# A change to a kernel

A Trainium2 kernel in raw Bass. Each change is traced through the code before it is run; then its result is given, and at the end why.

## The inputs

From the reference program:

~~~python
kernel_name = 'mk_seq_preln_d2_jaxref_r8_31c526'
~~~

The reference program's inputs, by name, type and shape:

~~~text
L0_attn_x: float32 [2, 1024, 128]
L0_attn_Wq: float32 [128, 128]
L0_attn_bq: float32 [128]
L0_attn_Wk: float32 [128, 128]
L0_attn_bk: float32 [128]
L0_attn_Wv: float32 [128, 128]
L0_attn_bv: float32 [128]
L0_attn_Wo: float32 [128, 128]
L0_attn_bo: float32 [128]
L0_ffn_w_gate: float32 [352, 128]
L0_ffn_w_up: float32 [352, 128]
L0_ffn_w_down: float32 [128, 352]
L1_attn_log_A: float32 [128, 32]
L1_attn_B_w: float32 [32, 128]
L1_attn_B_b: float32 [32]
L1_attn_C_w: float32 [32, 128]
L1_attn_C_b: float32 [32]
L1_attn_D_skip: float32 [128]
L1_attn_dt_w: float32 [128, 128]
L1_attn_dt_b: float32 [128]
L1_ffn_gate_w: float32 [128, 8]
L1_ffn_w1: float32 [8, 128, 512]
L1_ffn_b1: float32 [8, 512]
L1_ffn_w2: float32 [8, 512, 128]
L1_ffn_b2: float32 [8, 128]
~~~

## The kernel

This version passes the check below. Parts that the changes do not touch are left out, as marked.

~~~python
from contextlib import ExitStack
import numpy as np
import concourse.bass as bass
from concourse import mybir
F32 = mybir.dt.float32
BF16 = mybir.dt.bfloat16
F32R = mybir.dt.float32r
ALU = mybir.AluOpType
ACT = mybir.ActivationFunctionType
AX = mybir.AxisListType
P = 128
BATCH = 2
SEQ = 1024
TOKENS = BATCH * SEQ
D = 128
TILES = TOKENS // P
BANK = 512
CHUNKS = TOKENS // BANK
EPS = 1e-5
HEADS = 16
HD = D // HEADS
QUAD = 4
PASSES = BATCH * HEADS // QUAD
QC = QUAD * HD
KT = SEQ // P
PARTS = 3
PROD = PARTS * PARTS * HD
ROWS = 96
ATT_SCALE = 1.0 / float(np.sqrt(np.float32(HD)))
VW = 16
STEPS = 2 * KT
MAX_TILES = 2
SETS = 3
MIDS = [0.25, 0.75, 1.25, 1.75, 2.5, 3.5, 5.0]
HELPED = 3
JUMPS = [0.5, 0.5, 0.5, 0.5, 1.0, 1.0, 2.0]
FFN = 352
PEEL = 8
RING = 4
QB = 16
NSTATE = 32
EXPERTS = 8
HIDDEN = 512
HT = HIDDEN // P
UNITS = 2 * CHUNKS
WF = 6 * D + FFN
QMAX = 4 * FFN
def build_kernel(nc, i, out):
    ctx = ExitStack()
    def sb(name, shape, dt=F32):
        return ctx.enter_context(nc.sbuf_tensor(name, shape, dt))
    def sem(name):
        return ctx.enter_context(nc.semaphore(name))
    with ctx:
        ps = ctx.enter_context(nc.psum_tensor("ps", [P, 8, BANK], F32))
# ... lines 56 to 73 left out
        sel_b = sb("sel_b", [P, NSTATE], BF16)
# ... lines 75 to 82 left out
        def sb(name, shape, dt=F32):
            return phase.enter_context(nc.sbuf_tensor(name, shape, dt))
# ... lines 85 to 112 left out
        fs = sb("fs", [P, 2, QMAX], BF16)
        fg = sb("fg", [P, 4, QMAX], BF16)
        fg_high = sb("fg_high", [P, 2, 3, QMAX], BF16)
        fblk = sb("fblk", [P, 2, 3, QMAX // QB])
        silu = sb("silu", [P, 2, FFN])
        hid = sb("hid", [P, 2, 4 * FFN])
        hid_q = sb("hid_q", [P, 2, 4 * FFN])
        hid_t = sb("hid_t", [P, 3, BANK])
        phase.close()
        abar = sb("abar", [P, RING, SEQ])
        dbx = sb("dbx", [P, RING, SEQ])
        hst = sb("hst", [P, RING, SEQ])
        cbr = sb("cbr", [P, RING, SEQ])
        hc = sb("hc", [P, RING, SEQ])
        ln_u = sb("ln_u", [P, SEQ])
        a_neg = sb("a_neg", [P, NSTATE])
        dt = sb("dt", [P, TOKENS])
        dtx = sb("dtx", [P, TOKENS])
        zt = sb("zt", [P, TOKENS])
        bc32 = sb("bc32", [P, 2, TOKENS])
        bcp = sb("bcp", [P, 2, TOKENS], BF16)
        phase.close()
        w12 = [t[:, 0:2 * HIDDEN].rearrange("p (m c) -> p m c", c=HIDDEN) for t in (wf, wfq)]
        w12_h = sb("w12_h", [P, 2, 2, HIDDEN], F32R)
        w12_l = sb("w12_l", [P, 2, 2, HIDDEN], F32R)
# ... lines 138 to 154 left out
        q_dram = nc.dram_tensor("q_dram", (PASSES, 2, PARTS, QC, BANK), BF16, kind="Internal").ap()
        k_dram = nc.dram_tensor("k_dram", (PASSES, 2, PARTS, QC, BANK), BF16, kind="Internal").ap()
        o_dram = nc.dram_tensor("o_dram", (PASSES, P, SEQ), F32, kind="Internal").ap()
        c_dram = nc.dram_tensor("c_dram", (EXPERTS, TOKENS), F32, kind="Internal").ap()
        r_dram = nc.dram_tensor("r_dram", (BATCH, HEADS, SEQ), F32, kind="Internal").ap()
# ... lines 160 to 232 left out
        s_dt = sem("s_dt")
        s_bp = sem("s_bp")
        s_bp2 = sem("s_bp2")
        s_bp3 = [sem(f"s_bp3_{n}") for n in range(2)]
        s_rest3 = [sem(f"s_rest3_{n}") for n in range(2)]
        s_bc = sem("s_bc")
        s_a = sem("s_a")
        s_abar = sem("s_abar")
        s_bb = sem("s_bb")
        s_cb = sem("s_cb")
        s_dbx = sem("s_dbx")
        s_scan = sem("s_scan")
        s_cs = sem("s_cs")
        s_hc = sem("s_hc")
        s_y3 = sem("s_y3")
        s_yt = sem("s_yt")
        s_selb = sem("s_selb")
        s_lgps = sem("s_lgps")
        s_diff = sem("s_diff")
        s_ediff = sem("s_ediff")
        s_comb = sem("s_comb")
        s_combt_ps = sem("s_combt_ps")
        s_combt = sem("s_combt")
        s_b2 = sem("s_b2")
        s_l1 = sem("s_l1")
# ... lines 258 to 275 left out
        def dve_step(ins):
            count["dve"] += 1
            ins.then_inc(s_v1, 1)
            nc.vector.wait_ge(s_v1, count["dve"])
        def pool_step(ins):
            count["pool"] += 1
            ins.then_inc(s_p1, 1)
            nc.gpsimd.wait_ge(s_p1, count["pool"])
        def bc(ap2, n):
            return ap2.unsqueeze(2).to_broadcast([ap2.shape[0], ap2.shape[1], n])
        def norm_dve_a(k, h):
            a, b = h * TILES // 2, (h + 1) * TILES // 2
            dve_step(nc.vector.tensor_reduce(stat[:, 0, a:b], x[:, a:b, :], AX.X, ALU.add))
            dve_step(nc.vector.tensor_scalar(stat[:, 1, a:b], stat[:, 0, a:b], 1.0 / D, None, ALU.mult))
            if k:
                nc.vector.wait_ge(s_turned, 4 * k)
            nc.vector.tensor_tensor(xc[:, a:b, :], x[:, a:b, :], bc(stat[:, 1, a:b], D),
                                    ALU.subtract).then_inc(s_centred, 1)
        def norm_dve_var(k, h):
            a, b = h * TILES // 2, (h + 1) * TILES // 2
            nc.vector.wait_ge(s_squared, 2 * k + h + 1)
            nc.vector.tensor_reduce(stat[:, 2, a:b], sq[:, a:b, :], AX.X, ALU.add).then_inc(s_var, 1)
        def norm_dve_scale(k, h):
            a, b = h * TILES // 2, (h + 1) * TILES // 2
            u = 2 * k + h
            nc.vector.wait_ge(s_rstd, u + 1)
            nc.vector.wait_ge(s_centred, u + 1)
            nc.vector.tensor_tensor(xc[:, a:b, :], xc[:, a:b, :], bc(stat[:, 3, a:b], D),
                                    ALU.mult).then_inc(s_normed, 1)
        def norm_dve_b(k, h):
            norm_dve_var(k, h)
            norm_dve_scale(k, h)
        def norm_act(k, h):
            a, b = h * TILES // 2, (h + 1) * TILES // 2
            u = 2 * k + h
            nc.scalar.wait_ge(s_centred, u + 1)
            if k:
                nc.scalar.wait_ge(s_var, u - 1)
            if k == 2:
                nc.scalar.wait_ge(s_turned, 8)
            nc.scalar.activation(sq[:, a:b, :], xc[:, a:b, :], ACT.Square).then_inc(s_squared, 1)
        def norm_pool(k, h):
            a, b = h * TILES // 2, (h + 1) * TILES // 2
            u = 2 * k + h
            nc.gpsimd.wait_ge(s_var, u + 1)
            if k:
                nc.gpsimd.wait_ge(s_normed, u - 1)
            pool_step(nc.gpsimd.tensor_scalar(stat[:, 3, a:b], stat[:, 2, a:b], 1.0 / D, EPS, ALU.mult, ALU.add))
            nc.gpsimd.tensor_tensor(stat[:, 3, a:b], stat[:, 3, a:b], expo[:, a:b], ALU.pow).then_inc(s_rstd, 1)
        def turn_pe(k, g, bank=None):
            bank = g if bank is None else bank
            nc.tensor.wait_ge(s_normed, 2 * k + g // 2 + 1)
            if k:
                nc.tensor.wait_ge(s_xt, 4 * (k - 1) + g + 1)
            for j in range(4):
                mm = nc.tensor.transpose(ps[:, bank, j * P:(j + 1) * P], xc[:, 4 * g + j, :], ident[:])
            mm.then_inc(s_turned, 1)
        def turn_act(k, g, bank=None):
            bank = g if bank is None else bank
            nc.scalar.wait_ge(s_turned, 4 * k + g + 1)
            if k == 2:
                nc.scalar.wait_ge(s_gu, TILES)
            if k == 3:
                nc.scalar.wait_ge(s_skip, BATCH)
            nc.scalar.activation(xt[:, g * BANK:(g + 1) * BANK], ps[:, bank, :], ACT.Copy).then_inc(s_xt, 1)
        X_PIECE = (1, 3)
        HID_PIECE = (2, 4, 5, 6)
        def blocks(ap):
            return ap.rearrange("p (b k) -> p b k", k=QB)
        def x_half(t, h):
            return t[:, 8 * h:8 * h + 8, :].rearrange("p t c -> p (t c)")
        def quant_scale(n, src, ready=None):
            w = src.shape[1]
            blk = fblk[:, n % 2, :, 0:w // QB]
            if ready:
                nc.vector.wait_ge(*ready)
            if n >= 2:
                nc.vector.wait_ge(s_quant, n - 1)
            dve_step(nc.vector.tensor_reduce(blk[:, 0], blocks(src), AX.X, ALU.max, apply_absolute_value=True))
            dve_step(nc.vector.tensor_scalar(blk[:, 1], blk[:, 0], 1.0 / 6.0, 1e-12, ALU.mult, ALU.max))
            nc.vector.reciprocal(blk[:, 2], blk[:, 1]).then_inc(s_blk, 1)
# ... lines 357 to 371 left out
        def quant_act(n, w):
            nc.scalar.wait_ge(s_qx, n + 1)
            if n >= 2:
                nc.scalar.wait_ge(s_quant, n - 1)
                nc.scalar.wait_ge(s_ss, n - 1)
            nc.scalar.activation(fa[:, n % 2, 0:w], fx[:, n % 2, 0:w], ACT.Abs).then_inc(s_qa, 1)
            nc.scalar.activation(fs[:, n % 2, 0:w], fx[:, n % 2, 0:w], ACT.Sign).then_inc(s_qa, 1)
        def borders_act(n, w):
            nc.scalar.wait_ge(s_qa, 2 * (n + 1))
            for m in range(2):
                high = fg_high[:, n % 2, 1 + m, 0:w]
                nc.scalar.activation(high, fa[:, n % 2, 0:w], ACT.Sign, bias=borders[:, m:m + 1]).then_inc(s_border, 1)
                nc.scalar.wait_ge(s_border, 2 * (n - HELPED) + m + 1)
                nc.scalar.activation(high, high, ACT.Relu, scale=JUMPS[5 + m]).then_inc(s_high_act, 1)
# ... lines 386 to 413 left out
        N_CONST = 6 + 4 + 2
        N_W34 = 3 + 16 + 6
        LOADS = 16 * (2 * (PARTS + 1) + 1)
        @block.sync
        def _(sp):
# ... lines 419 to 457 left out
            def store_parts(u):
                c, kind = divmod(u, 2)
                sp.wait_ge(s_part3, u + 1)
                dst = (q_dram, k_dram)[kind]
                for g in range(QUAD):
                    sp.dma_start(dst[4 * (c // 2) + g, c % 2].rearrange("n c t -> c n t"),
                                 parts[QC * g:QC * g + QC, u % CHUNKS]).then_inc(s_parts_out[u % CHUNKS], 16)
            def load(it, p):
                for f in range(2):
                    sp.dma_start(qs[p][0:PROD, f], q_dram[bass.ds(it, 1), f].rearrange(
                        "o n (d h) t -> (o n d) (h t)", h=QUAD).unsqueeze(1).to_broadcast([PARTS * HD, PARTS, QUAD * BANK])).then_inc(s_qk[p], 16)
                    for a in range(PARTS):
                        sp.dma_start(ks[p][HD * PARTS * a:HD * PARTS * (a + 1), f], k_dram[bass.ds(it, 1), f].rearrange(
                            "o n (d h) t -> d (o n) (h t)", h=QUAD)).then_inc(s_qk[p], 16)
                sp.dma_start(qs[p][PROD:PROD + 2], fill[0:16, 0, 0:BANK]).then_inc(s_qk[p], 16)
            def store_maxima(it, p, half):
                sp.wait_ge(s_nmax, 2 * it + half + 1)
                for z in range(4):
                    sp.dma_start(
                        qs[p][PROD:PROD + 2, half].rearrange("n h (q t) -> n (h q) t", t=P)[:, :, 32 * z:32 * z + 32],
                        nmax_t[32 * z:32 * z + 32, half, :]).then_inc(s_nrow[half], 16)
            def store_out(it, half):
                sp.wait_ge(s_o, 2 * it + half + 2)
                sp.dma_start(o_dram[bass.ds(it, 1), :, half * BANK:(half + 1) * BANK].rearrange("o r t -> (o r) t"),
                             o_sb[:, half, :]).then_inc(s_o_out[half], 16)
# ... lines 483 to 495 left out
            def one_pass(it, p, more, again=None):
                if more:
                    store_maxima(it + 1, (p + 1) % SETS, 0)
                store_out(it, 0)
                if again is not None:
                    sp.wait_ge(s_pv, STEPS * (it + 1))
                    load(again, p)
                store_out(it, 1)
                if more:
                    store_maxima(it + 1, (p + 1) % SETS, 1)
            def load_out(b):
                sp.wait_ge(s_o_out[0], 16 * (4 * b + 4 + 1))
                sp.wait_ge(s_o_out[1], 16 * (4 * b + 4 + 1))
                rows = o_dram[4 * b:4 * b + 4].rearrange("q (h r) t -> (q h) r t", r=32)
                sp.dma_start(den[:, b], rows[:, HD]).then_inc(s_od[b], 16)
                sp.dma_start(num[:, b * SEQ:(b + 1) * SEQ], rows[:, 0:HD]).then_inc(s_num, 16)
                sp.wait_ge(s_rden, b + 1)
                sp.dma_start(r_dram[b].rearrange("h (c t) -> (h c) t", c=P // HEADS), den[:, b]).then_inc(s_od[b], 16)
                sp.wait_ge(s_od[b], 32)
                sp.dma_start(rden[:, b], r_dram[b].unsqueeze(1).to_broadcast([HEADS, HD, SEQ])).then_inc(s_num, 16)
                sp.wait_ge(s_num, 32 * (b + 1))
                sp.sem_inc(s_ready, 1)
# ... lines 518 to 524 left out
            def load_expert(e, p):
                sp.dma_start(w12[p][:, 0], i["L1_ffn_w1"][bass.ds(e, 1)].rearrange("o c h -> c (o h)")).then_inc(s_w12[p], 16)
                sp.dma_start(w12[p][:, 1].rearrange("p (t c) -> p t c", c=D),
                             i["L1_ffn_w2"][bass.ds(e, 1)].rearrange("o (t p) c -> p (o t) c", p=P)).then_inc(s_w12[p], 16)
            def load_gate(e, p):
                sp.dma_start(gate[:, p], c_dram[bass.ds(e, 1)].to_broadcast([P, TOKENS])).then_inc(s_gate[p], 16)
            sp.wait_ge(s_wft_ps, 1)
            load_expert(0, 0)
# ... lines 533 to 549 left out
        def _(pool):
# ... lines 551 to 553 left out
            nc.gpsimd.memset(fill[:, 0], 0.0)
            nc.gpsimd.memset(fill[:, 1], 1.0).then_inc(s_fill, 1)
            pool_step(nc.gpsimd.memset(expo[:], -0.5))
            for h in range(2):
# ... lines 558 to 562 left out
            def third_part(u):
                b = u % 2
                pool.wait_ge(s_rest, u + 1)
                pool.wait_ge(s_part2, u + 1)
                nc.gpsimd.tensor_tensor(parts[:, u % CHUNKS, 2], rest[:, b], parts[:, u % CHUNKS, 1], ALU.subtract).then_inc(s_part3, 1)
            for u in range(2 * CHUNKS):
                b = u % 2
                pool.wait_ge(s_part1, u + 1)
                if u >= 2:
                    pool.wait_ge(s_part3, u - 1)
                nc.gpsimd.tensor_tensor(rest[:, b], rot[:, b, 2], parts[:, u % CHUNKS, 0], ALU.subtract).then_inc(s_rest, 1)
                if u:
                    third_part(u - 1)
            third_part(2 * CHUNKS - 1)
            def values(it, p):
                nc.gpsimd.tensor_copy(vq[p][:, :, :, 0:HD], v[:, bass.ds(it, 1)].rearrange(
                    "p o k (h d) -> p (o k) h d", d=HD)).then_inc(s_vq, 1)
# ... lines 580 to 600 left out
            norm_pool(2, 1)
            def c_rest(b, before):
                w = slice(b * SEQ, (b + 1) * SEQ)
                pool.wait_ge(*before)
                pool.wait_ge(s_bc, 4 * (b + 1))
                pool.wait_ge(s_bp, 2 * b + 2)
                nc.gpsimd.tensor_tensor(bc32[64:P, 1, w], bc32[64:P, 1, w], bcp[64:P, 1, w], ALU.subtract).then_inc(s_rest3[1], 1)
                pool.wait_ge(s_rest3[1], b + 1)
            def c_last(b):
                w = slice(b * SEQ, (b + 1) * SEQ)
                pool.wait_ge(s_bp2, 2 * b + 2)
                nc.gpsimd.tensor_tensor(bcp[96:P, 1, w], bc32[96:P, 1, w], bcp[96:P, 1, w], ALU.subtract).then_inc(s_bp3[1], 1)
                pool.wait_ge(s_bp3[1], b + 1)
            c_rest(0, (s_rstd, 6))
            c_last(0)
            def outflow(b, n, slot):
                m = NSTATE * b + n
                pool.wait_ge(s_scan, m + 1)
                pool.wait_ge(s_cs, m + 1)
                if not (isinstance(m, int) and m < RING):
                    pool.wait_ge(s_y3, m - RING + 1)
                nc.gpsimd.tensor_tensor(hc[:, slot], hst[:, slot], cbr[:, slot], ALU.mult).then_inc(s_hc, 1)
            for b in range(BATCH):
                if b == 0:
                    for n in range(PEEL):
                        outflow(0, n, n % RING)
                        if n == 4:
                            c_rest(1, (s_hc, n + 1))
                    pool.wait_ge(s_hc, PEEL)
                    c_last(1)
                with pool.Fori(0 if b else PEEL // RING, NSTATE // RING) as k:
                    for n in range(RING):
                        outflow(b, RING * k + n, n)
            def split_weights(e, p):
                pool.wait_ge(s_w12[p], 16 * (e + 2 - p))
                nc.gpsimd.tensor_tensor(w12_h[:, p], w12[p], zero[:].unsqueeze(2).to_broadcast([P, 2, HIDDEN]),
                                        ALU.subtract).then_inc(s_w_h, 1)
                pool.wait_ge(s_w_h, e + 1)
                nc.gpsimd.tensor_tensor(w12_l[:, p], w12[p], w12_h[:, p].bitcast(F32), ALU.subtract).then_inc(s_w_l, 1)
            pool.wait_ge(s_hc, BATCH * NSTATE)
            pool.wait_ge(s_skip, BATCH)
            split_weights(0, 0)
            pool.wait_ge(s_w_l, 1)
            norm_pool(3, 0)
            norm_pool(3, 1)
# ... lines 646 to 651 left out
        def _(act):
            for h in range(2):
                norm_act(0, h)
            act.wait_ge(s_wt_ps, 1)
            nc.scalar.activation(wt[:, 0:4, :], ps[:, 4, :], ACT.Copy).then_inc(s_wt, 1)
            nc.scalar.activation(wt[:, 4:6, :], ps[:, 5, 0:2 * D], ACT.Copy).then_inc(s_wt, 1)
            nc.scalar.activation(bperm[:], ps[:, 5, 2 * D:2 * D + 4].rearrange("p (n k) -> p n k", k=2), ACT.Copy).then_inc(s_wt, 1)
            def second_part(u):
                act.wait_ge(s_rest, u + 1)
                nc.scalar.activation(parts[:, u % CHUNKS, 1], rest[:, u % 2], ACT.Copy).then_inc(s_part2, 1)
            turn_act(0, 0)
            turn_act(0, 1)
            for u in range(2 * CHUNKS):
                b = u % 2
                act.wait_ge(s_rope, u + 1)
                if u >= CHUNKS:
                    act.wait_ge(s_parts_out[u % CHUNKS], 16 * QUAD)
                nc.scalar.activation(parts[:, u % CHUNKS, 0], rot[:, b, 2], ACT.Copy).then_inc(s_part1, 1)
                if u:
                    second_part(u - 1)
# ... lines 672 to 674 left out
            second_part(2 * CHUNKS - 1)
            def one_pass(it, first, between={}):
                for s in range(STEPS):
                    if s in between:
# ... lines 679 to 689 left out
            def evacuate(it, half):
                act.wait_ge(s_pv, STEPS * it + KT * (half + 1))
                act.wait_ge(s_o_out[half], 16 * (it + 1))
                nc.scalar.activation(o_sb[:, half], ps[:, 7], ACT.Copy).then_inc(s_o, 1)
            for half in range(2):
                act.sem_inc(s_o_out[half], 16)
# ... lines 696 to 699 left out
            def turned_weights():
                act.wait_ge(s_wft_ps, 1)
                nc.scalar.activation(wgu_t[:], ps[:, 1:3, 0:FFN], ACT.Copy).then_inc(s_wft, 1)
                nc.scalar.activation(wd_t[:, 0:2], ps[:, 3, 0:2 * D].rearrange("p (t c) -> p t c", c=D), ACT.Copy).then_inc(s_wft, 1)
                nc.scalar.activation(wd_t[0:FFN - 2 * P, 2], ps[0:FFN - 2 * P, 3, 2 * D:3 * D], ACT.Copy).then_inc(s_wft, 1)
            def turned_x(g, bank):
                act.wait_ge(s_turned, 4 + g + 1)
                act.wait_ge(s_v_ps, 4)
                nc.scalar.activation(xt[:, g * BANK:(g + 1) * BANK], ps[:, bank, :], ACT.Copy).then_inc(s_xt, 1)
            def turned_hidden(g):
                for j in range(3):
                    rows = min(P, FFN - j * P)
                    act.wait_ge(s_ht_ps, 3 * g + j + 1)
                    if g:
                        act.wait_ge(s_down, g)
                    nc.scalar.activation(hid_t[0:rows, j], ps[0:rows, 4 + j], ACT.Copy).then_inc(s_ht, 1)
            def silus(t0, t1):
                for t in range(t0, t1):
                    act.wait_ge(s_gu, t + 1)
                    if t >= 2:
                        act.wait_ge(s_hid, t - 1)
                    nc.scalar.activation(silu[:, t % 2], ps[:, 2 * (t % 2), 0:FFN], ACT.Silu).then_inc(s_silu, 1)
# ... lines 722 to 747 left out
            act.wait_ge(s_dtw_ps, 1)
            nc.scalar.activation(ssm_t[:], ps[:, 0, 0:3 * D].rearrange("p (t c) -> p t c", c=D), ACT.Copy).then_inc(s_dtw, 1)
            nc.scalar.activation(b1t[:, 0:EXPERTS * HT], ps[:, 0, 3 * D:3 * D + EXPERTS * HT], ACT.Copy).then_inc(s_dtw, 1)
            nc.scalar.activation(sel_b[:], sel[:], ACT.Copy).then_inc(s_selb, 1)
            turn_act(2, 0)
            turn_act(2, 1)
            turned_hidden(3)
            def z_projected(c):
                w = slice(c * BANK, (c + 1) * BANK)
                act.wait_ge(s_zps, 3 * c + 1)
                nc.scalar.activation(zt[:, w], ps[:, 3], ACT.Identity, bias=cols[:, 0:1]).then_inc(s_z, 1)
            def softplus_exp(b):
                w = slice(b * SEQ, (b + 1) * SEQ)
                act.wait_ge(s_z, 2 * (b + 1))
                nc.scalar.activation(dt[:, w], zt[:, w], ACT.Abs).then_inc(s_e, 1)
                act.wait_ge(s_e, 2 * b + 1)
                nc.scalar.activation(dt[:, w], dt[:, w], ACT.Exp, scale=-1.0).then_inc(s_e, 1)
            def first_parts(b):
                w = slice(b * SEQ, (b + 1) * SEQ)
                act.wait_ge(s_bc, 4 * (b + 1))
                for n in range(2):
                    nc.scalar.activation(bcp[:, n, w], bc32[:, n, w], ACT.Copy).then_inc(s_bp, 1)
            def softplus_ln(b):
                w = slice(b * SEQ, (b + 1) * SEQ)
                act.wait_ge(s_u, b + 1)
                if b:
                    act.wait_ge(s_dt, 2 * b)
                nc.scalar.activation(ln_u[:], dtx[:, w], ACT.Ln).then_inc(s_ln, 1)
            def second_parts(b):
                w = slice(b * SEQ, (b + 1) * SEQ)
                for n in range(2):
                    act.wait_ge(s_rest3[n], b + 1)
                    nc.scalar.activation(bcp[64:P, n, w], bc32[64:P, n, w], ACT.Copy).then_inc(s_bp2, 1)
            z_projected(0)
            z_projected(1)
            norm_act(2, 1)
            nc.scalar.activation(a_neg[:], log_a[:], ACT.Exp).then_inc(s_a, 1)
            softplus_exp(0)
            first_parts(0)
            softplus_ln(0)
            turn_act(2, 2, 5)
            turn_act(2, 3, 6)
            second_parts(0)
            z_projected(2)
            z_projected(3)
            def factors(b, n, slot):
                m = NSTATE * b + n
                first = isinstance(m, int) and m < RING
                if not first:
                    act.wait_ge(s_scan, m - RING + 1)
                act.wait_ge(s_a, 2)
                nc.scalar.activation(abar[:, slot], dt[:, b * SEQ:(b + 1) * SEQ], ACT.Exp,
                                     scale=a_neg[:, bass.ds(n, 1)]).then_inc(s_abar, 1)
                act.wait_ge(s_cb, m + 1)
                if not first:
                    act.wait_ge(s_hc, m - RING + 1)
                nc.scalar.activation(cbr[:, slot], ps[:, 4:6], ACT.Copy).then_inc(s_cs, 1)
            act.wait_ge(s_a, 2)
            for b in range(BATCH):
                act.wait_ge(s_dt, 2 * b + 1)
                if b == 0:
                    for n in range(PEEL):
                        factors(0, n, n % RING)
                        if n in (1, 3, 4, 6):
                            {1: softplus_exp, 3: first_parts, 4: softplus_ln, 6: second_parts}[n](1)
                with act.Fori(0 if b else PEEL // RING, NSTATE // RING) as k:
                    for n in range(RING):
                        factors(b, RING * k + n, n)
            def turn_and_round(g):
                turn_act(3, g)
                nc.scalar.activation(xh[:, g * BANK:(g + 1) * BANK], ps[:, g], ACT.Copy).then_inc(s_xh, 1)
            act.sem_inc(s_gelu, HT)
            norm_act(3, 0)
# ... lines 821 to 823 left out
            def unit(k, u):
# ... lines 825 to 828 left out
                for h in range(HT):
# ... lines 830 to 832 left out
                    if h % 2:
                        act.wait_ge(s_gelu, HT * (m + 1) + h + 1)
                        nc.scalar.activation(act_h[:, u % 2, h - 1:h + 1], act_t[:, u % 2, h - 1:h + 1],
                                             ACT.Copy).then_inc(s_act_h, 1)
            turn_and_round(2)
            turn_and_round(3)
# ... lines 839 to 842 left out
            for n in range(2):
                act.wait_ge(s_combt_ps, n + 1)
                nc.scalar.activation(comb_t[:, n * SEQ:(n + 1) * SEQ].rearrange("e (g t) -> e g t", t=BANK), ps[0:EXPERTS, 4:6],
                                     ACT.Copy).then_inc(s_combt, 1)
            for c in range(CHUNKS):
                act.wait_ge(s_b2, c + 1)
                nc.scalar.activation(acc[:, c * BANK:(c + 1) * BANK], ps[:, 4 + c % 2], ACT.Copy).then_inc(s_acc, 1)
            for u in range(2, UNITS):
                unit(0, u)
# ... lines 852 to 859 left out
        def _(dve):
# ... lines 861 to 910 left out
            def inverse_denominators(b):
                dve.wait_ge(s_od[b], 16)
                nc.vector.reciprocal(den[:, b], den[:, b]).then_inc(s_rden, 1)
            def attention_out(b):
                w = slice(b * SEQ, (b + 1) * SEQ)
                dve.wait_ge(s_ready, b + 1)
                nc.vector.tensor_tensor(num[:, w], num[:, w], rden[:, b], ALU.mult).then_inc(s_att, 1)
                for g in (2 * b, 2 * b + 1):
                    dve_step(nc.vector.tensor_tensor(x[:, 4 * g:4 * g + 4, :], x[:, 4 * g:4 * g + 4, :],
                                                     bo_all[:].unsqueeze(1).to_broadcast([P, 4, D]), ALU.add))
                    dve.wait_ge(s_y, g + 1)
                    nc.vector.tensor_tensor(x[:, 4 * g:4 * g + 4, :], x[:, 4 * g:4 * g + 4, :],
                                            ps[:, 4 * b + g % 2, :].rearrange("p (t c) -> p t c", c=D), ALU.add).then_inc(s_res, 1)
# ... lines 924 to 935 left out
            def hidden(g):
                for t in range(4 * g, 4 * g + 4):
                    dve.wait_ge(s_silu, t + 1)
                    if g >= 2:
                        dve.wait_ge(s_qx, HID_PIECE[g - 2] + 1)
                    nc.vector.tensor_tensor(hid[:, g % 2, (t % 4) * FFN:(t % 4 + 1) * FFN], silu[:, t % 2],
                                            ps[:, 2 * (t % 2) + 1, 0:FFN], ALU.mult).then_inc(s_hid, 1)
                quant_scale(HID_PIECE[g], hid[:, g % 2], (s_hid, 4 * g + 4))
            def down(g):
                dve.wait_ge(s_down, g + 1)
                nc.vector.tensor_tensor(x[:, 4 * g:4 * g + 4, :], x[:, 4 * g:4 * g + 4, :],
                                        ps[:, 7].rearrange("p (t c) -> p t c", c=D), ALU.add).then_inc(s_res, 1)
# ... lines 948 to 967 left out
            def bc_projected(c):
                w = slice(c * BANK, (c + 1) * BANK)
                for n in range(2):
                    dve.wait_ge(s_zps, 3 * c + n + 2)
                    nc.vector.tensor_scalar(bc32[:, n, w], ps[:, 2 - n], cols[:, 1 + n:2 + n], None, ALU.add).then_inc(s_bc, 1)
            def softplus_u(b):
                w = slice(b * SEQ, (b + 1) * SEQ)
                dve.wait_ge(s_e, 2 * b + 2)
                nc.vector.tensor_scalar(dtx[:, w], dt[:, w], 1.0, None, ALU.add).then_inc(s_u, 1)
                dve.wait_ge(s_bp, 2 * b + 1)
                nc.vector.tensor_tensor(bc32[64:P, 0, w], bc32[64:P, 0, w], bcp[64:P, 0, w], ALU.subtract).then_inc(s_rest3[0], 1)
            def softplus_lost(b):
                w = slice(b * SEQ, (b + 1) * SEQ)
                dve.wait_ge(s_u, b + 1)
                dve_step(nc.vector.scalar_tensor_tensor(dt[:, w], dtx[:, w], 1.0, dt[:, w], ALU.subtract, ALU.subtract))
            def softplus_dt(b):
                w = slice(b * SEQ, (b + 1) * SEQ)
                dve.wait_ge(s_ln, b + 1)
                dve_step(nc.vector.tensor_tensor(dt[:, w], ln_u[:], dt[:, w], ALU.subtract))
                nc.vector.scalar_tensor_tensor(dt[:, w], zt[:, w], 0.0, dt[:, w], ALU.max, ALU.add).then_inc(s_dt, 1)
            def inflow_factor(b):
                w = slice(b * SEQ, (b + 1) * SEQ)
                dve.wait_ge(s_dt, 2 * b + 1)
                nc.vector.tensor_tensor(dtx[:, w], dt[:, w], xt[:, w], ALU.mult).then_inc(s_dt, 1)
                dve.wait_ge(s_bp2, 2 * b + 1)
                nc.vector.tensor_tensor(bcp[96:P, 0, w], bc32[96:P, 0, w], bcp[96:P, 0, w], ALU.subtract).then_inc(s_bp3[0], 1)
            down(3)
            bc_projected(0)
# ... lines 996 to 998 left out
            norm_dve_b(2, 1)
            dve.wait_ge(s_a, 1)
            nc.vector.tensor_scalar(a_neg[:], a_neg[:], -1.0, None, ALU.mult).then_inc(s_a, 1)
            dve.wait_ge(s_bc, 4)
            softplus_u(0)
# ... lines 1004 to 1007 left out
            bc_projected(3)
            def inflow(b, n, slot):
                m = NSTATE * b + n
                dve.wait_ge(s_bb, m + 1)
                if not (isinstance(m, int) and m < RING):
                    dve.wait_ge(s_scan, m - RING + 1)
                nc.vector.tensor_tensor(dbx[:, slot].rearrange("p (k t) -> p k t", k=2),
                                        dtx[:, b * SEQ:(b + 1) * SEQ].rearrange("p (k t) -> p k t", k=2),
                                        ps[:, 2 * (slot % 2):2 * (slot % 2) + 2], ALU.mult).then_inc(s_dbx, 1)
            def scan(b, n, slot):
                m = NSTATE * b + n
                dve.wait_ge(s_dbx, m + 1)
                dve.wait_ge(s_abar, m + 1)
                if not (isinstance(m, int) and m < RING):
                    dve.wait_ge(s_hc, m - RING + 1)
                nc.vector.tensor_tensor_scan(hst[:, slot], abar[:, slot], dbx[:, slot], 0.0, ALU.mult, ALU.add).then_inc(s_scan, 1)
            def skip(b):
                w = slice(b * SEQ, (b + 1) * SEQ)
                dve.wait_ge(s_y3, NSTATE * (b + 1))
                nc.vector.scalar_tensor_tensor(zt[:, w].rearrange("p (k t) -> p k t", k=2),
                                               xt[:, w].rearrange("p (k t) -> p k t", k=2), cols[:, 3:4],
                                               ps[:, 6:8], ALU.mult, ALU.add).then_inc(s_skip, 1)
            def add_scanned(b):
                for g in (2 * b, 2 * b + 1):
                    dve.wait_ge(s_yt, g + 1)
                    nc.vector.tensor_tensor(x[:, 4 * g:4 * g + 4, :], x[:, 4 * g:4 * g + 4, :],
                                            ps[:, g].rearrange("p (t c) -> p t c", c=D), ALU.add).then_inc(s_res, 1)
                dve.wait_ge(s_res, 8 + 2 * (b + 1))
            dve.wait_ge(s_dt, 2)
            inflow(0, 0, 0)
            for b in range(BATCH):
                for n in range(PEEL):
                    inflow(b, n + 1, (n + 1) % RING)
                    scan(b, n, n % RING)
                    if b and n == 1:
                        skip(b - 1)
                    if b == 0 and n in (2, 4, 5, 7):
                        {2: softplus_u, 4: softplus_lost, 5: softplus_dt, 7: inflow_factor}[n](1)
                dve.wait_ge(s_dt, 2 * BATCH)
                with dve.Fori(PEEL // RING, NSTATE // RING - 1) as k:
                    for n in range(RING):
                        inflow(b, RING * k + n + 1, (n + 1) % RING)
                        scan(b, RING * k + n, n)
                for n in range(NSTATE - RING, NSTATE):
                    if NSTATE * b + n + 1 < BATCH * NSTATE:
                        inflow(*divmod(NSTATE * b + n + 1, NSTATE), (n + 1) % RING)
                    scan(b, n, n % RING)
            add_scanned(0)
            norm_dve_a(3, 0)
            skip(BATCH - 1)
            norm_dve_var(3, 0)
            add_scanned(1)
            def lower_x(c):
                w = slice(c * BANK, (c + 1) * BANK)
                dve.wait_ge(s_xh, c + 1)
                nc.vector.tensor_tensor(xl[:, w], xt[:, w], xh[:, w].bitcast(F32), ALU.subtract).then_inc(s_xl, 1)
            norm_dve_a(3, 1)
            norm_dve_scale(3, 0)
            norm_dve_b(3, 1)
            lower_x(0)
            lower_x(1)
            def next_bias(e, p):
                nc.vector.tensor_scalar(b1_now[:, p], b1t[:, bass.ds(HT * e, HT)], 1.0, None, ALU.mult).then_inc(s_b1_now, 1)
            dve.sem_inc(s_moe, 2)
            dve.wait_ge(s_dtw, 2)
            next_bias(0, 0)
            next_bias(1, 1)
            def second_parts(k, u):
                m = UNITS * k + u
                for h in (0, 2):
                    dve.wait_ge(s_act_h, 2 * m + h // 2 + 1)
                    nc.vector.tensor_tensor(act_l[:, u % 2, h:h + 2], act_t[:, u % 2, h:h + 2],
                                            act_h[:, u % 2, h:h + 2].bitcast(F32), ALU.subtract).then_inc(s_act_l, 1)
                if u % CHUNKS == CHUNKS - 1:
                    next_bias(2 * k + 2 + u // CHUNKS, u // CHUNKS)
# ... lines 1083 to 1110 left out
            def combine(k, u):
                m = UNITS * k + u
                e, c = divmod(u, CHUNKS)
                w = slice(c * BANK, (c + 1) * BANK)
                if c == 0:
                    dve.wait_ge(s_gate[e], 16 * (k + 1))
                dve.wait_ge(s_l2, m + 3)
                dve.wait_ge(s_moe, m + 2)
                nc.vector.tensor_tensor(term[:], ps[:, 6 + u % 2], gate[:, e, w], ALU.mult).then_inc(s_term, 1)
                dve.wait_ge(s_term, m + 1)
                nc.vector.tensor_tensor(acc[:, w], acc[:, w], term[:], ALU.add).then_inc(s_moe, 1)
            def add_experts(c):
                dve.wait_ge(s_back, c + 1)
                nc.vector.tensor_tensor(x[:, 4 * c:4 * c + 4, :], x[:, 4 * c:4 * c + 4, :],
                                        ps[:, 4 + c % 2].rearrange("p (t c) -> p t c", c=D), ALU.add).then_inc(s_final, 1)
# ... lines 1126 to 1149 left out
        def _(pe):
# ... lines 1151 to 1180 left out
            def score_half(it, p, t, kk):
                half, h, q = t // 16, t % 16 // 4, t % 4
                if kk == 0 and not (isinstance(it, int) and it == 0 and t < 2):
                    pe.wait_ge(s_max, 32 * it + t - 1)
                mm = nc.tensor.matmul(ps[:, 2 * (t % 2) + kk], qs[p][:, half, h, q * P:(q + 1) * P],
                                      ks[p][:, kk, h, :], start=True, stop=True)
                if kk == 1:
                    mm.then_inc(s_score, 1)
# ... lines 1189 to 1209 left out
            def products(it, p, s):
                half, kt = divmod(s, KT)
                if s == 0:
                    pe.wait_ge(s_vq, it + 1)
                if kt == 0:
                    pe.wait_ge(s_o, 2 * it + half + 1)
                pe.wait_ge(s_exp, 4 * STEPS * it + 4 * s + 4)
                for j in range(QUAD):
                    mm = nc.tensor.matmul(ps[32 * j:32 * j + VW, 7], vq[p][:, kt, j, :], prob[:, (4 * s + j) % 8],
                                          start=(kt == 0), stop=(kt == KT - 1))
                mm.then_inc(s_pv, 1)
# ... lines 1221 to 1229 left out
            def project_out(b):
                pe.wait_ge(s_att, b + 1)
                if b:
                    pe.wait_ge(s_exp, 4 * STEPS * PASSES)
                for g in (2 * b, 2 * b + 1):
                    for j in range(4):
                        t = 4 * g + j
                        mm = nc.tensor.matmul(ps[:, 4 * b + g % 2, j * P:(j + 1) * P], num[:, t * P:(t + 1) * P], wt[:, 5, :],
                                              start=True, stop=True)
                    mm.then_inc(s_y, 1)
            def turn_weights():
                pe.wait_ge(s_quant, 1)
                pe.wait_ge(s_res, 2)
                for n in range(2):
                    for j in range(3):
                        rows = min(P, FFN - j * P)
                        nc.tensor.transpose(ps[:, 1 + n, j * P:j * P + rows], wfq[0:rows, (3 * n + j) * D:(3 * n + j + 1) * D],
                                            ident[0:rows, 0:rows])
                for j in range(3):
                    rows = min(P, FFN - j * P)
                    mm = nc.tensor.transpose(ps[0:rows, 3, j * D:(j + 1) * D], wfq[:, 6 * D + j * P:6 * D + j * P + rows], ident[:])
                mm.then_inc(s_wft_ps, 1)
            def turn_x(g, bank):
                for j in range(4):
                    mm = nc.tensor.transpose(ps[:, bank, j * P:(j + 1) * P], sq[:, 4 * g + j, :], ident[:])
                mm.then_inc(s_turned, 1)
            def gate_up(g):
                for t in range(4 * g, 4 * g + 4):
                    pe.wait_ge(s_xt, 4 + (2 if g < 2 else g + 1))
                    if t >= 2:
                        pe.wait_ge(s_hid, t - 1)
                    for n in range(2):
                        mm = nc.tensor.matmul(ps[:, 2 * (t % 2) + n, 0:FFN], xt[:, t * P:(t + 1) * P], wgu_t[:, n, :],
                                              start=True, stop=True)
                    mm.then_inc(s_gu, 1)
            def turn_hidden(g):
                pe.wait_ge(s_quant, HID_PIECE[g] + 1)
                for j in range(3):
                    rows = min(P, FFN - j * P)
                    if g:
                        pe.wait_ge(s_ht, 3 * g - 3 + j + 1)
                    for t in range(4):
                        mm = nc.tensor.transpose(ps[0:rows, 4 + j, t * P:(t + 1) * P],
                                                 hid_q[:, g % 2, t * FFN + j * P:t * FFN + j * P + rows], ident[:])
                    mm.then_inc(s_ht_ps, 1)
            def down(g):
                pe.wait_ge(s_ht, 3 * g + 3)
                if g:
                    pe.wait_ge(s_res, 4 + g)
                else:
                    pe.wait_ge(s_o, 2 * PASSES + 1)
                for t in range(4):
                    for j in range(3):
                        rows = min(P, FFN - j * P)
                        mm = nc.tensor.matmul(ps[:, 7, t * D:(t + 1) * D], hid_t[0:rows, j, t * P:(t + 1) * P],
                                              wd_t[0:rows, j, :], start=(j == 0), stop=(j == 2))
                mm.then_inc(s_down, 1)
# ... lines 1287 to 1317 left out
            def project(c):
                pe.wait_ge(s_xt, 8 + max(c, 1) + 1)
                for n in range(3):
                    if c:
                        if n:
                            pe.wait_ge(s_bc, 2 * (c - 1) + n)
                        else:
                            pe.wait_ge(s_z, c)
                    nc.tensor.matmul(ps[:, 3 - n], ssm_t[:, n], xt[:, c * BANK:(c + 1) * BANK],
                                     start=True, stop=True).then_inc(s_zps, 1)
            down(3)
            project(0)
            project(1)
            pe.wait_ge(s_ht, 12)
            turn_pe(2, 2, 5)
            turn_pe(2, 3, 6)
            project(2)
            project(3)
            def rows(b, n, slot):
                m = NSTATE * b + n
                first = isinstance(m, int) and m < 2
                pick = sel_b[:, bass.ds(n, 1)].to_broadcast([P, P])
                if not first:
                    pe.wait_ge(s_dbx, m - 1)
                for k in range(2):
                    mm = nc.tensor.matmul(ps[:, 2 * (slot % 2) + k], pick, bcp[:, 0, b * SEQ + k * BANK:b * SEQ + (k + 1) * BANK],
                                          start=True, stop=True)
                mm.then_inc(s_bb, 1)
                if not (isinstance(m, int) and m < 1):
                    pe.wait_ge(s_cs, m)
                for k in range(2):
                    mm = nc.tensor.matmul(ps[:, 4 + k], pick, bcp[:, 1, b * SEQ + k * BANK:b * SEQ + (k + 1) * BANK],
                                          start=True, stop=True)
                mm.then_inc(s_cb, 1)
            def total(b, n, slot):
                m = NSTATE * b + n
                first = isinstance(n, int) and n == 0
                last = isinstance(n, int) and n == NSTATE - 1
                pe.wait_ge(s_hc, m + 1)
                if first and b:
                    pe.wait_ge(s_skip, b)
                for k in range(2):
                    mm = nc.tensor.matmul(ps[:, 6 + k], ident[:], hc[:, slot, k * BANK:(k + 1) * BANK], start=first, stop=last)
                mm.then_inc(s_y3, 1)
            pe.wait_ge(s_selb, 1)
            pe.wait_ge(s_xt, 12)
            pe.wait_ge(s_z, CHUNKS)
            pe.wait_ge(s_bc, 2 * CHUNKS)
            def turn_y(b):
                pe.wait_ge(s_skip, b + 1)
                for g in (2 * b, 2 * b + 1):
                    for j in range(4):
                        t = 4 * g + j
                        mm = nc.tensor.transpose(ps[:, g, j * P:(j + 1) * P], zt[:, t * P:(t + 1) * P], ident[:])
                    mm.then_inc(s_yt, 1)
            LAG = RING - 1
            for b in range(BATCH):
                for n in range(2):
                    pe.wait_ge(s_bp3[n], b + 1)
                for n in range(RING):
                    rows(b, n, n)
                    if b and n < LAG:
                        total(b - 1, NSTATE - LAG + n, (n + 1) % RING)
                total(b, 0, 0)
                with pe.Fori(1, NSTATE // RING) as k:
                    for n in range(RING):
                        rows(b, RING * k + n, n)
                        total(b, RING * k + n - LAG, (n + 1) % RING)
            pe.wait_ge(s_dbx, BATCH * NSTATE)
            turn_y(0)
            for n in range(LAG):
                total(BATCH - 1, NSTATE - LAG + n, (n + 1) % RING)
            turn_y(1)
            pe.wait_ge(s_res, 12)
            turn_pe(3, 0)
            turn_pe(3, 1)
            def split_product(dst, w_h, w_l, r_h, r_l, start, stop):
                nc.tensor.matmul(dst, w_l, r_h, start=start, stop=False)
                nc.tensor.matmul(dst, w_h, r_l, start=False, stop=False)
                return nc.tensor.matmul(dst, w_h, r_h, start=False, stop=stop)
            def first_product(k, u):
                m = UNITS * k + u
                e, c = divmod(u, CHUNKS)
                w = slice(c * BANK, (c + 1) * BANK)
                if c == 0:
                    pe.wait_ge(s_w_l, 2 * k + e + 1)
                for h in range(HT):
                    pe.wait_ge(s_gelu, HT * m + h + 1)
                    cols = slice(h * P, (h + 1) * P)
                    split_product(ps[:, h], w12_h[:, e, 0, cols], w12_l[:, e, 0, cols], xh[:, w], xl[:, w],
                                  True, True).then_inc(s_l1, 1)
            def second_product(k, u):
                m = UNITS * k + u
                e = u // CHUNKS
                pe.wait_ge(s_moe, m + 1)
                for h in range(HT):
                    if h % 2 == 0:
                        pe.wait_ge(s_act_l, 2 * m + h // 2 + 1)
                    cols = slice(h * D, (h + 1) * D)
                    mm = split_product(ps[:, 6 + u % 2], w12_h[:, e, 1, cols], w12_l[:, e, 1, cols],
                                       act_h[:, u % 2, h], act_l[:, u % 2, h], h == 0, h == HT - 1)
                mm.then_inc(s_l2, 1)
            def turn_back(c):
                pe.wait_ge(s_moe, 2 + UNITS * (EXPERTS // 2) - CHUNKS + c + 1)
                if c >= 2:
                    pe.wait_ge(s_final, c - 1)
                for j in range(4):
                    mm = nc.tensor.transpose(ps[:, 4 + c % 2, j * P:(j + 1) * P], acc[:, c * BANK + j * P:c * BANK + (j + 1) * P], ident[:])
                mm.then_inc(s_back, 1)
            pe.sem_inc(s_l2, 2)
            turn_pe(3, 2)
            turn_pe(3, 3)
            pe.wait_ge(s_cs, BATCH * NSTATE)
            for t in range(TILES):
                pe.wait_ge(s_xt, 12 + t // 4 + 1)
                mm = nc.tensor.matmul(ps[:, 4, t * EXPERTS:(t + 1) * EXPERTS], xt[:, t * P:(t + 1) * P], wgate[:],
                                      start=True, stop=True)
            mm.then_inc(s_lgps, 1)
            pe.wait_ge(s_xh, CHUNKS)
            pe.wait_ge(s_xl, 2)
            first_product(0, 0)
            first_product(0, 1)
            second_product(0, 0)
            pe.wait_ge(s_comb, 1)
            for n in range(2):
# ... lines 1443 to 1448 left out
            for c in range(CHUNKS):
                if c >= 2:
                    pe.wait_ge(s_acc, c - 1)
                nc.tensor.matmul(ps[:, 4 + c % 2], b2[:], comb_t[:, c * BANK:(c + 1) * BANK], start=True, stop=True).then_inc(s_b2, 1)
            pe.wait_ge(s_xl, CHUNKS)
            for u in range(2, UNITS):
# ... lines 1455 to 1473 left out
def constants():
# ... lines 1475 to 1487 left out
    return {
# ... lines 1489 to 1492 left out
        "cos": np.tile(np.cos(ang), (HEADS, 1)).astype(f32)[order],
        "sin": np.tile(np.sin(ang) * sign, (HEADS, 1)).astype(f32)[order],
    }
def kernel(**inputs):
# ... lines 1497 to 1500 left out
    for name, a in {**inputs, **constants()}.items():
        a = np.ascontiguousarray(a)
        arrays["in_" + name] = a
        aps[name] = nc.dram_tensor("in_" + name, a.shape, mybir.dt.from_np(a.dtype), kind="ExternalInput").ap()
    out = nc.dram_tensor("out_x", (BATCH, SEQ, D), F32, kind="ExternalOutput").ap()
# ... lines 1506 to 1509 left out
~~~

## The check

Each version is built for the chip and then run in the instruction-level simulator with its race detector on. The run must end, and the outputs must be finite and agree with the reference within bounds. A version can fail by a data race, a semaphore race, a deadlock, NaN or inf, wrong values, a read of memory that it has not written, or a refusal by the build. The simulator fills memory that was never written with NaN and refuses most reads of bytes that still belong to an earlier tile.

## Change 1, to the kernel above

~~~diff
--- before.py
+++ after.py
@@ -122,7 +122,6 @@
         abar = sb("abar", [P, RING, SEQ])
         dbx = sb("dbx", [P, RING, SEQ])
         hst = sb("hst", [P, RING, SEQ])
-        cbr = sb("cbr", [P, RING, SEQ])
         hc = sb("hc", [P, RING, SEQ])
         ln_u = sb("ln_u", [P, SEQ])
         a_neg = sb("a_neg", [P, NSTATE])
@@ -242,7 +241,6 @@
         s_cb = sem("s_cb")
         s_dbx = sem("s_dbx")
         s_scan = sem("s_scan")
-        s_cs = sem("s_cs")
         s_hc = sem("s_hc")
         s_y3 = sem("s_y3")
         s_yt = sem("s_yt")
@@ -613,24 +611,9 @@
                 pool.wait_ge(s_bp3[1], b + 1)
             c_rest(0, (s_rstd, 6))
             c_last(0)
-            def outflow(b, n, slot):
-                m = NSTATE * b + n
-                pool.wait_ge(s_scan, m + 1)
-                pool.wait_ge(s_cs, m + 1)
-                if not (isinstance(m, int) and m < RING):
-                    pool.wait_ge(s_y3, m - RING + 1)
-                nc.gpsimd.tensor_tensor(hc[:, slot], hst[:, slot], cbr[:, slot], ALU.mult).then_inc(s_hc, 1)
-            for b in range(BATCH):
-                if b == 0:
-                    for n in range(PEEL):
-                        outflow(0, n, n % RING)
-                        if n == 4:
-                            c_rest(1, (s_hc, n + 1))
-                    pool.wait_ge(s_hc, PEEL)
-                    c_last(1)
-                with pool.Fori(0 if b else PEEL // RING, NSTATE // RING) as k:
-                    for n in range(RING):
-                        outflow(b, RING * k + n, n)
+            c_rest(1, (s_scan, 5))
+            pool.wait_ge(s_scan, PEEL)
+            c_last(1)
             def split_weights(e, p):
                 pool.wait_ge(s_w12[p], 16 * (e + 2 - p))
                 nc.gpsimd.tensor_tensor(w12_h[:, p], w12[p], zero[:].unsqueeze(2).to_broadcast([P, 2, HIDDEN]),
@@ -798,11 +781,6 @@
                 act.wait_ge(s_a, 2)
                 nc.scalar.activation(abar[:, slot], dt[:, b * SEQ:(b + 1) * SEQ], ACT.Exp,
                                      scale=a_neg[:, bass.ds(n, 1)]).then_inc(s_abar, 1)
-                act.wait_ge(s_cb, m + 1)
-                if not first:
-                    act.wait_ge(s_hc, m - RING + 1)
-                nc.scalar.activation(cbr[:, slot], ps[:, 4:6], ACT.Copy).then_inc(s_cs, 1)
-            act.wait_ge(s_a, 2)
             for b in range(BATCH):
                 act.wait_ge(s_dt, 2 * b + 1)
                 if b == 0:
@@ -1021,6 +999,14 @@
                 if not (isinstance(m, int) and m < RING):
                     dve.wait_ge(s_hc, m - RING + 1)
                 nc.vector.tensor_tensor_scan(hst[:, slot], abar[:, slot], dbx[:, slot], 0.0, ALU.mult, ALU.add).then_inc(s_scan, 1)
+            def outflow(m, slot):
+                dve.wait_ge(s_scan, m + 1)
+                dve.wait_ge(s_cb, m + 1)
+                if not (isinstance(m, int) and m < RING):
+                    dve.wait_ge(s_y3, m - RING + 1)
+                nc.vector.tensor_tensor(hc[:, slot].rearrange("p (k t) -> p k t", k=2),
+                                        hst[:, slot].rearrange("p (k t) -> p k t", k=2),
+                                        ps[:, 4:6], ALU.mult).then_inc(s_hc, 1)
             def skip(b):
                 w = slice(b * SEQ, (b + 1) * SEQ)
                 dve.wait_ge(s_y3, NSTATE * (b + 1))
@@ -1039,7 +1025,9 @@
                 for n in range(PEEL):
                     inflow(b, n + 1, (n + 1) % RING)
                     scan(b, n, n % RING)
-                    if b and n == 1:
+                    if b or n:
+                        outflow(NSTATE * b + n - 1, (n - 1) % RING)
+                    if b and n == 2:
                         skip(b - 1)
                     if b == 0 and n in (2, 4, 5, 7):
                         {2: softplus_u, 4: softplus_lost, 5: softplus_dt, 7: inflow_factor}[n](1)
@@ -1048,10 +1036,13 @@
                     for n in range(RING):
                         inflow(b, RING * k + n + 1, (n + 1) % RING)
                         scan(b, RING * k + n, n)
+                        outflow(NSTATE * b + RING * k + n - 1, (n - 1) % RING)
                 for n in range(NSTATE - RING, NSTATE):
                     if NSTATE * b + n + 1 < BATCH * NSTATE:
                         inflow(*divmod(NSTATE * b + n + 1, NSTATE), (n + 1) % RING)
                     scan(b, n, n % RING)
+                    outflow(NSTATE * b + n - 1, (n - 1) % RING)
+            outflow(BATCH * NSTATE - 1, RING - 1)
             add_scanned(0)
             norm_dve_a(3, 0)
             skip(BATCH - 1)
@@ -1333,6 +1324,15 @@
             turn_pe(2, 3, 6)
             project(2)
             project(3)
+            def rows_c(b, n):
+                m = NSTATE * b + n
+                pick = sel_b[:, bass.ds(n, 1)].to_broadcast([P, P])
+                if not (isinstance(m, int) and m < 1):
+                    pe.wait_ge(s_hc, m)
+                for k in range(2):
+                    mm = nc.tensor.matmul(ps[:, 4 + k], pick, bcp[:, 1, b * SEQ + k * BANK:b * SEQ + (k + 1) * BANK],
+                                          start=True, stop=True)
+                mm.then_inc(s_cb, 1)
             def rows(b, n, slot):
                 m = NSTATE * b + n
                 first = isinstance(m, int) and m < 2
@@ -1343,12 +1343,11 @@
                     mm = nc.tensor.matmul(ps[:, 2 * (slot % 2) + k], pick, bcp[:, 0, b * SEQ + k * BANK:b * SEQ + (k + 1) * BANK],
                                           start=True, stop=True)
                 mm.then_inc(s_bb, 1)
-                if not (isinstance(m, int) and m < 1):
-                    pe.wait_ge(s_cs, m)
-                for k in range(2):
-                    mm = nc.tensor.matmul(ps[:, 4 + k], pick, bcp[:, 1, b * SEQ + k * BANK:b * SEQ + (k + 1) * BANK],
-                                          start=True, stop=True)
-                mm.then_inc(s_cb, 1)
+                if isinstance(n, int) and n == 0:
+                    if b:
+                        rows_c(b - 1, NSTATE - 1)
+                else:
+                    rows_c(b, n - 1)
             def total(b, n, slot):
                 m = NSTATE * b + n
                 first = isinstance(n, int) and n == 0
@@ -1383,6 +1382,7 @@
                     for n in range(RING):
                         rows(b, RING * k + n, n)
                         total(b, RING * k + n - LAG, (n + 1) % RING)
+            rows_c(BATCH - 1, NSTATE - 1)
             pe.wait_ge(s_dbx, BATCH * NSTATE)
             turn_y(0)
             for n in range(LAG):
@@ -1427,7 +1427,7 @@
             pe.sem_inc(s_l2, 2)
             turn_pe(3, 2)
             turn_pe(3, 3)
-            pe.wait_ge(s_cs, BATCH * NSTATE)
+            pe.wait_ge(s_hc, BATCH * NSTATE)
             for t in range(TILES):
                 pe.wait_ge(s_xt, 12 + t // 4 + 1)
                 mm = nc.tensor.matmul(ps[:, 4, t * EXPERTS:(t + 1) * EXPERTS], xt[:, t * P:(t + 1) * P], wgate[:],
~~~

### Trace

1. The hunks in order.
- Allocation: `cbr` goes (RING*SEQ*4 = 16 KiB per partition), so `hc`, `ln_u`, `a_neg`, `dt`, `dtx`, `zt`, `bc32`, `bcp` move down.
- Semaphores: `s_cs` goes.
- Pool: `outflow` and its loops go; `c_rest(1, (s_scan, 5))`, `wait_ge(s_scan, PEEL)` and `c_last(1)` remain.
- ACT: the copy of banks 4:6 goes, with its waits on `s_cb` and `s_hc`, and one `s_a` wait.
- DVE: new `outflow(m, slot)` reads `hst` and banks 4:6, writes `hc` and increments `s_hc`. It is called one state behind `scan`; `skip(b-1)` moves from n=1 to n=2, and one final call is added.
- PE: `rows_c(b, n)` fills banks 4:6 one state late, waiting on `s_hc`. One is added after the loops, and the logits wait becomes `s_hc` at 64.

2. Is the new DVE operand set legal? `hst[:, slot]` and `hc[:, slot]` are viewed as [128,2,512], and `ps[:, 4:6]` is [128,2,512] fp32. One input is in PSUM and the output is in SBUF. The Trainium skill, in its PSUM page, allows a VectorE instruction one PSUM tensor input, and only one is used here. `inflow` has the same shape with another bank pair. Legal.

3. Start of the pipeline, b=0. PE issues B0; B1, C0; B2, C1 (waits `s_hc`≥1); B3, C2 (waits 2); then total(0) (waits 1).
- DVE n=0: inflow 1, scan 0, no outflow.
- n=1: inflow 2 needs `s_bb`≥3, which is B2. B2 waits `s_dbx`≥1 and precedes C1. Then scan 1, and outflow 0 needs `s_cb`≥1, given by C0. `s_hc`=1.
- n=2: inflow 3 needs B3. C1 stands before it, and its `s_hc`≥1 is met. Outflow 1 needs `s_cb`≥2, given by C1. `s_hc`=2, so C2 proceeds.
No cycle here.

4. Middle trip, m=12. Does inflow 13 wait for something behind outflow 11? It needs B13. Before B13 stand C11 (needs `s_hc`≥11, outflow 10, done in DVE's trip 11) and total(9) (needs `s_hc`≥10). B13 itself waits `s_dbx`≥12, inflow 11. Outflow 11 then needs `s_cb`≥12, which C11 gives, and `s_y3`≥8, total(7), issued after B10. Scan 12 needs `s_hc`≥9. Every requirement lies in an earlier trip.

5. Slots and dynamic indices. At k=2, n=0 the DVE loop calls `outflow(NSTATE*b + 8 + 0 - 1, 3)`: state 7, slot 3. At n=3 it is state 10, slot 2. The loop ends at n=27 and the tail covers 28 to 31, with outflows 27 to 30. In PE's `Fori(1, 8)` the first `rows_c` is state 3, the last state 30. `isinstance(n, int) and n == 0` is false for a loop expression, and no such n equals 0. The states match one for one.

6. The batch seam. rows(1,0) issues B32, then `rows_c(0, 31)`, whose wait is `s_hc`≥31. Outflow 30 runs in DVE's n=31 trip of batch 0, after inflow 32, which needs only B32. B32 comes before that C. `s_bp3` at 2 must come first: DVE's `inflow_factor(1)` at n=7 and Pool's `c_last(1)` supply both. C31 reads batch 0's half of `bcp`. DVE n=0 of batch 1 then runs outflow 31 from `hst` slot 3.

7. Does moving `skip(0)` to n=2 lock against `total(1, 0)`? `skip(0)` waits `s_y3`≥32, given by total(0,31), issued after rows(1,2). rows(1,2) holds C33, which waits `s_hc`≥33, outflow 32, done at n=1. inflow(1,3) before the skip needs B35, which follows total(0,31), and does not need total(1,0). C34 in rows(1,3) needs `s_hc`≥34, outflow 33, issued just before the skip. Then `s_skip`=1 frees total(1,0) and inflow(1,4) gets B36 afterwards. The order of steps works, and banks 6:8 are read before `start` overwrites them.

8. Drain. PE's last loop trip has B63, C62, total(60). The extra C63 waits `s_hc`≥63, outflow 62, in DVE's n=31 trip. The final outflow 63 follows. Its `s_y3`≥60 is total(59). `turn_y(0)` has `s_dbx`≥64 and `s_skip`≥1; totals 61 to 63 then run, and `skip(1)` sees 64. Before it, `add_scanned(0)` needs only `s_yt`≥2. All reachable.

9. Can PE write banks 4:6 while DVE reads them? C of state m waits `s_hc`≥m, so outflow m-1 has completed; outflow m waits `s_cb`≥m+1, carried on C's last matmul. C0 follows `s_xt`≥12 and `s_ht`≥12, so ACT's older readers of banks 4 and 5 are finished. The logits into bank 4 wait `s_hc`≥64. That is exact exclusion.

10. SBUF hazards on the ring. Outflow reads `hst` behind an explicit `dve.wait_ge(s_scan, m + 1)`, needed because the skill's VectorE page says DRAIN does not make a same-engine read-after-write safe. Scan m reuses its slot after `s_hc`≥m-3, which is outflow m-4. `hc` reuse waits `s_y3`≥m-3, which is total m-4.

11. ACT runs further ahead now. `abar` reuse still has `s_scan`≥m-3. For `softplus_ln(1)`, the wait `s_dt`≥2 guards `ln_u` and `s_u`≥2 guards its input. Negated `a_neg` is covered by `act.wait_ge(s_a, 2)` kept inside `factors`.

12. Pool and ACT together: `second_parts(1)` after factors 6 needs `s_rest3[1]`≥2, which waits `s_scan`≥5. Scan 4 needs `abar` 4, already issued. DVE's `softplus_u(1)` at n=2 needs `s_e`≥4 and `s_bp`≥3, both produced by ACT before factors 4. `s_scan`≥8 needs factors 7, which follows `second_parts(1)`, not `c_last(1)`. No loop. `c_last(1)` keeps `s_bp2`≥4.

13. Do shifted addresses expose later buffers? `w12_h` and `w12_l` are 8 KiB each and fill exactly `abar`'s 16 KiB. `split_weights` waits `s_hc`≥64, past every scan. `xh` is written after `s_skip`≥2 and turns that PE issues after `turn_y(1)`; `xl` follows it. Earlier-phase data: the first write into the region is `z_projected(0)` after `s_zps`, which PE issues after down(3). The allocations at lines 138 to 154 and some loads are left out and cannot be judged.

14. Weighing: slots, counts and seams agree, and no certain or possible fault emerged. The riskiest access is DVE's read of `ps[:, 4:6]` against PE's next C rows, closed by `pe.wait_ge(s_hc, m)` in `rows_c`. The remaining doubt is the unseen later allocations. The forecast is that the version passes.

Verdict before the run: it passes the check (chance of passing: 88 in 100).

### Result

The version passed the check. It also gave the right result on a Trainium2 chip.

## Why change 1 passed

A near version deadlocked:

~~~text
DeadlockException: Deadlock detected!
simulate(): machine quiescent with 34 timeline(s) still parked — deadlock:
  core 0 I-2209: parked on SemWait { wait: SyncWait { sync_type: semaphore, id: 181, ant_name: Some("s_u"), wait_mode: sem_ge_imm, wait_value: Some(2), wait_reg: None }, receive_overhead_ns: 4 }
  core 0 I-3594: parked on SemWait { wait: SyncWait { sync_type: semaphore, id: 193, ant_name: Some("s_bb"), wait_mode: sem_ge_imm, wait_value: Some(3), wait_reg: None }, receive_overhead_ns: 7 }
[cut]
~~~

From that version to this one:

~~~diff
--- before.py
+++ after.py
@@ -1028,5 +1028,5 @@
                     if b or n:
                         outflow(NSTATE * b + n - 1, (n - 1) % RING)
-                    if b and n == 3:
+                    if b and n == 2:
                         skip(b - 1)
                     if b == 0 and n in (2, 4, 5, 7):
@@ -1325,4 +1325,13 @@
             project(2)
             project(3)
+            def rows_c(b, n):
+                m = NSTATE * b + n
+                pick = sel_b[:, bass.ds(n, 1)].to_broadcast([P, P])
+                if not (isinstance(m, int) and m < 1):
+                    pe.wait_ge(s_hc, m)
+                for k in range(2):
+                    mm = nc.tensor.matmul(ps[:, 4 + k], pick, bcp[:, 1, b * SEQ + k * BANK:b * SEQ + (k + 1) * BANK],
+                                          start=True, stop=True)
+                mm.then_inc(s_cb, 1)
             def rows(b, n, slot):
                 m = NSTATE * b + n
@@ -1335,10 +1344,9 @@
                                           start=True, stop=True)
                 mm.then_inc(s_bb, 1)
-                if not (isinstance(m, int) and m < 1):
-                    pe.wait_ge(s_hc, m)
-                for k in range(2):
-                    mm = nc.tensor.matmul(ps[:, 4 + k], pick, bcp[:, 1, b * SEQ + k * BANK:b * SEQ + (k + 1) * BANK],
-                                          start=True, stop=True)
-                mm.then_inc(s_cb, 1)
+                if isinstance(n, int) and n == 0:
+                    if b:
+                        rows_c(b - 1, NSTATE - 1)
+                else:
+                    rows_c(b, n - 1)
             def total(b, n, slot):
                 m = NSTATE * b + n
@@ -1375,4 +1383,5 @@
                         rows(b, RING * k + n, n)
                         total(b, RING * k + n - LAG, (n + 1) % RING)
+            rows_c(BATCH - 1, NSTATE - 1)
             pe.wait_ge(s_dbx, BATCH * NSTATE)
             turn_y(0)
~~~

The place most likely to break is the pairing of one PE queue and one DVE queue. DVE runs `inflow` of state n+1 before `outflow` of state n-1, while `rows_c` must wait for the previous `outflow` because banks 4:6 are single-buffered (`pe.wait_ge(s_hc, m)`).

In the near version, `rows` issued the C product of its own state right after the B product. At DVE's n=1, `inflow` of state 2 waits for `s_bb` at 3, which is B2. B2 stood behind C1 on PE. C1 waits for `s_hc` at 1, from `outflow(0)`, which DVE issues later in that same trip. The message shows the `s_bb` wait parked at 3. The parked `s_u` wait at 2 is likely ACT's `softplus_ln(1)`, since `softplus_u(1)` comes only at DVE's n=2. The message names neither instruction's lines.

The other changed line, `skip` at n=2 instead of n=3, is not what the message reports, since the run stopped before it. By the code it removes a later lock: at n=3 of batch 1, inflow(1,4) needs B36, which stands behind total(1,0), which waits for `skip(0)`.

Now `rows_c(b, n - 1)` puts C1 behind B2. In general C of state m-1 precedes B of state m+1 and needs `outflow` m-2, finished in DVE's previous trip. The same wait still stops PE from overwriting banks 4:6 under DVE's read. The deciding rule is that each queue issues in order, so what a wait needs must not stand behind a wait for work that comes later on the waiting queue.

The trace in hindsight. The forecast was right. Steps 3 and 4 decided it: B2 before C1, then C11 and total(9) needing only outflows of earlier trips.

Two exclusive claims are false. Step 6, "inflow 32, which needs only B32": it also waits for `s_scan` at 29. Step 8, "needs only `s_yt`≥2": `add_scanned(0)` also waits for `s_res` at 10. Both waits are met by DVE work already ahead of them, so neither changes the conclusion.

Step 13's overlay of `w12_h` and `w12_l` on `abar` follows from the printed order of the allocations after each `phase.close()`. Its "first write into the region" rested on left-out code. The pass leaves no fault seen there in the simulator, and the chip run gave the right result. The near version's stall at `s_bb` 3 confirms the order step 3 relied on.

To carry over. When a consumer moves onto an engine that already issues the next state's work, write both queues' orders for the first trips and check that no product the earlier instruction needs sits behind one waiting for the later instruction.
